# A change to a kernel

A Trainium2 kernel in Tile for eight cores. Each change is traced through the code before it is run; then its result is given, and at the end why.

## The inputs

From the reference program:

~~~python
kernel_name = 'mk_audio_tower_d1_tok_audfeat512_r4_913191'
~~~

The reference program's inputs, by name, type and shape, before any split over the cores:

~~~text
x: bfloat16 [16, 32, 750]
L0_tok_W_ve: bfloat16 [128, 32]
L0_tok_b_ve: bfloat16 [128]
L0_tok_W_lin: bfloat16 [128, 128]
L0_tok_b_lin: bfloat16 [128]
L0_attn_wq: bfloat16 [128, 128]
L0_attn_bq: bfloat16 [128]
L0_attn_wk: bfloat16 [128, 128]
L0_attn_bk: bfloat16 [128]
L0_attn_wv: bfloat16 [128, 128]
L0_attn_bv: bfloat16 [128]
L0_attn_wg: bfloat16 [128, 128]
L0_attn_bg: bfloat16 [128]
L0_ffn_Wr: bfloat16 [128, 8]
L0_ffn_W1: bfloat16 [8, 128, 512]
L0_ffn_b1: bfloat16 [8, 512]
L0_ffn_W2: bfloat16 [8, 512, 128]
L0_ffn_b2: bfloat16 [8, 128]
~~~

## The kernel

This version passes the check below.

~~~python
import numpy as np
import ml_dtypes
import concourse.bass as bass
from concourse import mybir
from concourse.libnrt import PhysicalAddress, logical_to_physical_core_id
from concourse.kernels.custom_comms.operand import get_peer_info
from concourse.kernels.custom_comms.mesh import tile_mesh_allgather_device, tile_mesh_alltoall_device
F32 = mybir.dt.float32
BF = mybir.dt.bfloat16
A = mybir.ActivationFunctionType
OP = mybir.AluOpType
X = mybir.AxisListType.X
GROUPS = [list(range(8))]
NB, T, E, H = 2, 750, 128, 8
C = 125
NCH = 6
NT = 12
CAP = 1024
ITERS = 26
SLOT = 64
def input_shard_spec():
    return {"x": (("core_a", "core_b", "hbm"), None, None)}
def _consts():
    gam = 1.0 - 2.0 ** (-5.0 - np.arange(H, dtype=np.float64))
    t = np.arange(T)
    hd = np.repeat(np.arange(H), 16)
    g = gam[hd]
    q = 0.25 * g[:, None] ** (-t[None, :].astype(np.float64))
    qt = np.zeros((128, 2, T))
    qt[hd % 2 == 0, 0] = q[hd % 2 == 0]
    qt[hd % 2 == 1, 1] = q[hd % 2 == 1]
    vt = np.zeros((128, NCH, 128))
    for n in range(NCH):
        vt[:C, n] = g[None, :] ** (n * C + np.arange(C)[:, None])
    eye = np.eye(128)
    cen = eye - 1.0 / 128
    bm = (hd[:, None] == hd[None, :]).astype(np.float64)
    f = np.concatenate([eye, cen, bm], axis=1).astype(np.float32)
    mask = np.zeros((128, C))
    mask[:C] = (np.arange(C)[:, None] >= np.arange(C)[None, :])
    incl = (np.arange(128)[:, None] <= np.arange(C)[None, :])
    iota = np.tile(np.arange(1, SLOT + 1), (128, 1))
    b = np.concatenate([eye, np.full((128, 128), 1.0 / 128), mask, incl, np.ones((128, C)), iota], axis=1).astype(ml_dtypes.bfloat16)
    return f, b, qt.reshape(128, -1).astype(np.float32), vt.reshape(128, -1).astype(np.float32)
def kernel(tc, ins, outs):
    nc = tc.nc
    out = outs[0]
    v, s, p, g = nc.vector, nc.scalar, nc.tensor, nc.gpsimd
    fc, bc_, qtab_np, vtab_np = _consts()
    d_fc = nc.inline_tensor(fc, name="c_f32")
    d_bc = nc.inline_tensor(bc_, name="c_bf16")
    d_qt = nc.inline_tensor(qtab_np, name="c_qt")
    d_vt = nc.inline_tensor(vtab_np, name="c_vt")
    with tc.sbuf_pool(name="cst", bufs=1) as cp, tc.sbuf_pool(name="wk", bufs=2) as wp:
        def ct(shape, dt, name):
            return cp.tile(shape, dt, name=name)
        xs = ct([64, T], BF, "xs")
        nc.sync.dma_start(out=xs[:], in_=ins["x"].rearrange("b c t -> (b c) t"))
        cb = ct([128, 381 + 2 * C + SLOT], BF, "cb")
        nc.scalar.dma_start(out=cb[:], in_=d_bc[:, :])
        cf = ct([128, 384], F32, "cf")
        nc.scalar.dma_start(out=cf[:], in_=d_fc[:, :])
        wn = ct([128, 5, 128], BF, "wn")
        for i, k in enumerate(["L0_tok_W_lin", "L0_attn_wq", "L0_attn_wk", "L0_attn_wv", "L0_attn_wg"]):
            nc.sync.dma_start(out=wn[:, i, :], in_=ins[k][:, :])
        wve = ct([128, 32], BF, "wve")
        nc.sync.dma_start(out=wve[:], in_=ins["L0_tok_W_ve"][:, :])
        cols = ct([128, 4], BF, "cols")
        for i, k in enumerate(["L0_tok_b_ve", "L0_tok_b_lin", "L0_attn_bq", "L0_attn_bk"]):
            nc.sync.dma_start(out=cols[:, i:i + 1], in_=ins[k].rearrange("(p o) -> p o", o=1))
        wr = ct([128, 8], BF, "wr")
        nc.sync.dma_start(out=wr[:], in_=ins["L0_ffn_Wr"][:, :])
        brow = ct([1, 384], BF, "brow")
        for i, k in enumerate(["L0_attn_bk", "L0_attn_bv", "L0_attn_bg"]):
            nc.sync.dma_start(out=brow[:, i * 128:(i + 1) * 128], in_=ins[k].rearrange("(o p) -> o p", o=1))
        qtab = ct([128, 2, T], F32, "qtab")
        nc.scalar.dma_start(out=qtab[:].rearrange("p a t -> p (a t)"), in_=d_qt[:, :])
        vtab = ct([128, NCH, 128], F32, "vtab")
        nc.scalar.dma_start(out=vtab[:].rearrange("p a t -> p (a t)"), in_=d_vt[:, :])
        w1 = ct([128, 8, 512], BF, "w1")
        w2 = ct([128, 8, 4, 128], BF, "w2")
        for e in range(8):
            nc.scalar.dma_start(out=w1[:, e, :], in_=ins["L0_ffn_W1"][e])
        for e in range(8):
            nc.scalar.dma_start(out=w2[:, e, :, :], in_=ins["L0_ffn_W2"][e].rearrange("(k p) d -> p k d", p=128))
        b1b = ct([128, 8, 4], BF, "b1b")
        for e in range(8):
            nc.gpsimd.dma_start(out=b1b[:, e, :], in_=ins["L0_ffn_b1"][e].rearrange("(k p) -> p k", p=128))
        b2b = ct([128, 8], BF, "b2b")
        nc.gpsimd.dma_start(out=b2b[:], in_=ins["L0_ffn_b2"].rearrange("e d -> d e"))
        every = ct([128, 8, 4, 384], BF, "every")
        g.memset(every[:].rearrange("p r g d -> p (r g d)").bitcast(F32), 0.0)
        identb = cb[:, 0:128]
        onesm = cb[:, 128:256]
        tri = cb[:, 256:381]
        incl = cb[:, 381:381 + C]
        oneb = cb[:, 381 + C:381 + 2 * C]
        iota = cb[:, 381 + 2 * C:381 + 2 * C + SLOT]
        identf = cf[:, 0:128]
        cenf = cf[:, 128:256]
        bmf = cf[:, 256:384]
        ones1 = ct([1, 128], BF, "ones1")
        v.memset(ones1[:], 1.0)
        wvef = ct([128, 2, 65], F32, "wvef")
        blf = ct([128, 65], F32, "blf")
        v.memset(wvef[:], 0.0)
        v.memset(blf[:], 0.0)
        for b in range(2):
            v.tensor_scalar(wvef[:, b, 32 * b:32 * b + 32], wve[:], 0.05, None, OP.mult)
            v.tensor_copy(wvef[:, b, 64:65], cols[:, 0:1])
        v.tensor_copy(blf[:, 64:65], cols[:, 1:2])
        bqk = ct([128, 2], F32, "bqk")
        v.tensor_copy(bqk[:], cols[:, 2:4])
        b1f = ct([128, 8, 4], F32, "b1f")
        g.tensor_copy(b1f[:], b1b[:])
        b2f = ct([128, 8], F32, "b2f")
        g.tensor_copy(b2f[:], b2b[:])
        wlinf = ct([128, 128], F32, "wlinf")
        v.tensor_copy(wlinf[:], wn[:, 0, :])
        wrf = ct([128, 8], F32, "wrf")
        v.tensor_copy(wrf[:], wr[:])
        wlt = ct([128, 256], F32, "wlt")
        w2b = ct([65, 2, 256], F32, "w2b")
        wT = ct([128, 4, 128], BF, "wT")
        wrc = ct([128, 8], F32, "wrc")
        with tc.psum_pool(name="pw", bufs=1) as pp:
            pt = pp.tile([128, 4, 128], BF, name="pt")
            for i in range(4):
                p.transpose(pt[:, i, :], wn[:, 1 + i, :], identb)
            v.tensor_copy(wT[:], pt[:])
            pl = pp.tile([128, 256], F32, name="pl")
            p.matmul(pl[:], lhsT=wlinf[:], rhs=cf[:, 0:256], start=True, stop=True)
            v.tensor_copy(wlt[:], pl[:])
            for b in range(2):
                p2 = pp.tile([65, 256], F32, name=f"p2{b}")
                p.matmul(p2[:], lhsT=wvef[:, b, :], rhs=wlt[:], start=True, stop=False)
                p.matmul(p2[:], lhsT=blf[:], rhs=cf[:, 0:256], start=False, stop=True)
                v.tensor_copy(w2b[:, b, :], p2[:])
            pr = pp.tile([128, 8], F32, name="pr")
            p.matmul(pr[:], lhsT=cenf, rhs=wrf[:], start=True, stop=True)
            v.tensor_copy(wrc[:], pr[:])
        d = ct([64, T], F32, "d")
        v.memset(d[:, 0:1], 0.0)
        v.tensor_tensor(d[:, 1:T], xs[:, 1:T], xs[:, 0:T - 1], OP.subtract)
        nine = ct([64, T], F32, "nine")
        g.memset(nine[:], 0.9)
        ini = ct([64, 1], F32, "ini")
        v.tensor_scalar(ini[:], d[:, T - 1:T], 10.0, None, OP.mult)
        sf = ct([64, T], F32, "sf")
        sb = ct([64, T], F32, "sb")
        v.tensor_tensor_scan(sf[:], nine[:], d[:], 0.0, OP.mult, OP.add)
        v.tensor_tensor_scan(sb[:, ::-1], nine[:], d[:, ::-1], ini[:], OP.mult, OP.add)
        sm = ct([65, T], F32, "sm")
        g.memset(sm[64:65, :], 1.0)
        v.tensor_tensor(sm[0:64, :], sf[:], sb[:], OP.add)
        eps = ct([128, 1], F32, "eps")
        v.memset(eps[:], 1e-5)
        xn = ct([128, 2, T], BF, "xn")
        qT = ct([128, 2, 2, T], BF, "qT")
        kT = ct([128, 2, T], BF, "kT")
        with tc.psum_pool(name="pl1", bufs=2) as pp:
            for b in range(2):
                for hf in range(2):
                    sl = slice(375 * hf, 375 * hf + 375)
                    ph = pp.tile([128, 375], F32, name="ph")
                    p.matmul(ph[:], lhsT=w2b[:, b, 128:256], rhs=sm[:, sl], start=True, stop=True)
                    sq = wp.tile([128, 375], BF, name="sq")
                    s.activation(sq[:], ph[:], A.Square)
                    pv = pp.tile([128, 375], F32, name="pv")
                    p.matmul(pv[:], lhsT=onesm, rhs=sq[:], start=True, stop=True)
                    rs = wp.tile([128, 375], F32, name="rs")
                    s.activation(rs[:], pv[:], A.Ln, bias=eps[:])
                    s.activation(rs[:], rs[:], A.Exp, scale=-0.5)
                    v.tensor_tensor(xn[:, b, sl], ph[:], rs[:], OP.mult)
                    pq = pp.tile([128, 375], F32, name="pq")
                    p.matmul(pq[:], lhsT=wT[:, 0, :], rhs=xn[:, b, sl], start=True, stop=True)
                    for eo in range(2):
                        v.scalar_tensor_tensor(qT[:, eo, b, sl], pq[:], bqk[:, 0:1], qtab[:, eo, sl], OP.add, OP.mult)
                    pk = pp.tile([128, 375], F32, name="pk")
                    p.matmul(pk[:], lhsT=wT[:, 1, :], rhs=xn[:, b, sl], start=True, stop=True)
                    s.activation(kT[:, b, sl], pk[:], A.Identity, bias=bqk[:, 1:2])
        kk = ct([128, NCH, 2, 128], BF, "kk")
        vv = ct([128, NCH, 2, 128], BF, "vv")
        gt = ct([128, NCH, 2, 128], F32, "gt")
        with tc.psum_pool(name="pkv", bufs=2) as pp:
            for n in range(NCH):
                pg = pp.tile([128, 2, 512], F32, name="pg")
                for b in range(2):
                    p.matmul(pg[:C, b, 0:384], lhsT=ones1[:, 0:C], rhs=brow[:], start=True, stop=False)
                    p.matmul(pg[:C, b, 0:384], lhsT=xn[:, b, n * C:(n + 1) * C],
                             rhs=wT[:, 1:4, :].rearrange("p a t -> p (a t)"), start=False, stop=True)
                s.copy(kk[:C, n], pg[:C, :, 0:128])
                th = wp.tile([128, 2, 128], F32, name="th")
                s.activation(th[:C], pg[:C, :, 256:384], A.Tanh, scale=0.5)
                v.tensor_tensor(vv[:C, n], pg[:C, :, 128:256], vtab[:C, n:n + 1, :].to_broadcast([C, 2, 128]), OP.mult)
                v.scalar_tensor_tensor(gt[:C, n], th[:C], 1.0, pg[:C, :, 256:384], OP.add, OP.mult)
        h2 = ct([128, NT, 128], F32, "h2")
        st6 = ct([128, NT, 6], F32, "st6")
        mv = ct([128, NT, 2], F32, "mv")
        with tc.psum_pool(name="pst", bufs=1) as pps, tc.psum_pool(name="po", bufs=1) as ppo, \
                tc.psum_pool(name="pkvs", bufs=1) as ppk:
            kvp = ppk.tile([128, 2, 128], F32, name="kvp")
            S = None
            for n in range(NCH - 1, -1, -1):
                cs = slice(n * C, (n + 1) * C)
                sm_t = []
                for gi in range(4):
                    ps = pps.tile([128, 2, 2, C], F32, name=f"ps{gi}")
                    r = slice(32 * gi, 32 * gi + 32)
                    for b in range(2):
                        p.matmul(ps[:C, b], lhsT=kT[r, b, cs], rhs=qT[r, :, b, cs], start=True, stop=True)
                    sT = wp.tile([128, 2, 2, C], BF, name=f"sT{gi}")
                    if gi < 2:
                        v.tensor_tensor(sT[:C].rearrange("p a b c -> p (a b) c"), ps[:C].rearrange("p a b c -> p (a b) c"),
                                        tri[:C].unsqueeze(1).to_broadcast([C, 4, C]), OP.mult)
                    else:
                        s.copy(sT[:C], ps[:C])
                        g.affine_select(sT[:C].rearrange("p a b c -> p (a b) c"), sT[:C].rearrange("p a b c -> p (a b) c"),
                                        pattern=[[0, 4], [-1, C]], compare_op=OP.is_ge, fill=0.0, base=0, channel_multiplier=1)
                    sm_t.append(sT)
                for b in range(2):
                    po = ppo.tile([128, 128], F32, name=f"po{b}")
                    first = True
                    if S is not None:
                        for eo in range(2):
                            p.matmul(po[:C], lhsT=qT[:, eo, b, cs], rhs=S[:, b, :], start=first, stop=False, skip_group_check=True)
                            first = False
                    for h in range(8):
                        p.matmul(po[:C, 16 * h:16 * h + 16], lhsT=sm_t[h // 2][:C, b, h % 2, :], rhs=vv[:C, n, b, 16 * h:16 * h + 16],
                                 start=first, stop=(h == 7), skip_group_check=True)
                        first = False
                    t = b * NCH + n
                    ph = ppo.tile([128, 128], F32, name="ph1")
                    p.matmul(ph[:C], lhsT=sm[:, cs], rhs=w2b[:, b, 0:128], start=True, stop=True)
                    u = wp.tile([128, 128], F32, name="u")
                    v.scalar_tensor_tensor(u[:C], po[:C], 0.5, gt[:C, n, b, :], OP.mult, OP.mult)
                    v.tensor_tensor(h2[:C, t, :], ph[:C], u[:C], OP.add)
                    v.bn_stats(st6[:C, t, :], h2[:C, t, :])
                    v.bn_aggr(mv[:C, t, :], st6[:C, t, :])
                if n > 0:
                    for b in range(2):
                        p.matmul(kvp[:, b, :], lhsT=kk[:C, n, b, :], rhs=vv[:C, n, b, :], start=(n == NCH - 1 and b == 0), stop=(n == 1),
                                 skip_group_check=True)
                    S = wp.tile([128, 2, 128], BF, name="S")
                    v.tensor_tensor(S[:], kvp[:], bmf.unsqueeze(1).to_broadcast([128, 2, 128]), OP.mult)
        lg = ct([128, 8, NT], F32, "lg")
        rs2 = ct([128, NT], F32, "rs2")
        xf = ct([128, NT, 128], BF, "xf")
        h2T = ct([128, NT, C], BF, "h2T")
        v.memset(lg[:], -1e30)
        s.activation(rs2[:C], mv[:C, :, 1], A.Ln, bias=eps[:C])
        s.activation(rs2[:C], rs2[:C], A.Exp, scale=-0.5)
        with tc.psum_pool(name="ptr", bufs=2) as pp:
            plg = pp.tile([128, NT, 8], F32, name="plg", bufs=1)
            for t0 in range(0, NT, 4):
                px = pp.tile([128, 4, C], F32, name="px")
                for k in range(4):
                    p.transpose(px[:, k, :], h2[:C, t0 + k, :], identf[:C, :C])
                hT = wp.tile([128, 4, C], F32, name="hT")
                s.copy(hT[:], px[:])
                g.tensor_copy(h2T[:, t0:t0 + 4, :], hT[:])
                for k in range(4):
                    p.matmul(plg[:C, t0 + k, :], lhsT=hT[:, k, :], rhs=wrc[:], start=True, stop=True)
            v.tensor_tensor(lg[:C].rearrange("p e t -> p t e"), plg[:C], rs2[:C].unsqueeze(2).to_broadcast([C, NT, 8]), OP.mult)
            for t in range(NT):
                v.tensor_scalar(xf[:C, t, :], h2[:C, t, :], mv[:C, t, 0:1], rs2[:C, t:t + 1], OP.subtract, OP.mult)
        le = ct([128, 8, NT], F32, "le")
        tile_mesh_alltoall_device(tc, le[:], lg[:], replica_groups=GROUPS)
        mx2 = ct([128, 2], F32, "mx2")
        v.tensor_reduce(mx2[:C, 0:1], le[:C], mybir.AxisListType.XY, OP.max)
        v.tensor_reduce(mx2[:C, 1:2], le[:C], mybir.AxisListType.XY, OP.min)
        v.tensor_scalar(mx2[:C, 1:2], mx2[:C, 1:2], -1.0, None, OP.mult)
        res = ct([128, 4], F32, "res")
        onesf = ct([128, 128], F32, "onesf")
        g.memset(onesf[:], 1.0)
        steps = ct([128, ITERS], F32, "steps")
        lo = ct([128, 1], F32, "lo")
        th_ = ct([128, 1], F32, "th_")
        cnt = ct([128, 1], F32, "cnt")
        dd = ct([128, 1], F32, "dd")
        scr = ct([128, 96], BF, "scr")
        with tc.psum_pool(name="pth", bufs=2) as pp:
            pm = pp.tile([2, 128], F32, name="pm")
            p.transpose(pm[:, :C], mx2[:C, :], identf[:C, :C])
            m2 = ct([2, 1], F32, "m2")
            v.tensor_reduce(m2[:], pm[:, :C], X, OP.max)
            dg = ct([2, 2], F32, "dg")
            v.tensor_scalar(dg[:], identf[:2, :2], m2[:], None, OP.mult)
            pb = pp.tile([128, 2], F32, name="pb")
            p.matmul(pb[:], lhsT=onesf[:2, :], rhs=dg[:], start=True, stop=True)
            mm = ct([128, 2], F32, "mm")
            v.tensor_copy(mm[:], pb[:])
            rng = ct([128, 1], F32, "rng")
            v.tensor_tensor(rng[:], mm[:, 0:1], mm[:, 1:2], OP.add)
            for k in range(ITERS):
                g.tensor_scalar(steps[:, k:k + 1], rng[:], 2.0 ** -(k + 1), 1.0, OP.mult, OP.mult)
            v.tensor_scalar(lo[:], mm[:, 1:2], -1.0, None, OP.mult)
            v.tensor_copy(res[:, 1:2], mm[:, 0:1])
            nm = ct([128, 1], F32, "nm")
            v.tensor_scalar(nm[:], mm[:, 0:1], -1.0, None, OP.mult)
            ex = ct([128, 96], F32, "ex")
            es = ct([128, 1], F32, "es")
            s.activation(ex[:C], le[:C].rearrange("p a b -> p (a b)"), A.Exp, bias=nm[:C], accum_out=es[:C])
            pe_ = pp.tile([128, 1], F32, name="pe_")
            p.matmul(pe_[:], lhsT=onesf[:C, :], rhs=es[:C], start=True, stop=True)
            v.reciprocal(res[:, 2:3], pe_[:])
            lef = le[:C].rearrange("p a b -> p (a b)")
            for k in range(ITERS):
                v.tensor_tensor(th_[:], lo[:], steps[:, k:k + 1], OP.add)
                v.tensor_scalar(scr[:C], lef, th_[:C], None, OP.is_ge, OP.add, accum_out=cnt[:C])
                pc = pp.tile([128, 1], F32, name="pc")
                p.matmul(pc[:], lhsT=onesf[:C, :], rhs=cnt[:C], start=True, stop=True)
                v.tensor_scalar(dd[:], pc[:], CAP - 0.5, steps[:, k:k + 1], OP.is_ge, OP.mult)
                v.tensor_tensor(lo[:], lo[:], dd[:], OP.add)
            v.tensor_copy(res[:, 0:1], lo[:])
            v.memset(res[:, 3:4], 0.0)
        allr = ct([128, 8, 4], F32, "allr")
        tile_mesh_allgather_device(tc, allr[:], res[:], "R p f -> S p R f", replica_groups=GROUPS)
        wt = ct([128, 8, NT], F32, "wt")
        mk = ct([128, 8, 4, 3], F32, "mk")
        mkb = ct([128, 8, 4, 3], BF, "mkb")
        cmb = ct([128, 8, 4, 3], BF, "cmb")
        wb = ct([128, 8, NT], BF, "wb")
        posb = ct([128, 8, NT], BF, "posb")
        mkf = mk[:].rearrange("p e g i -> p e (g i)")
        v.memset(cmb[:C, :, :, 0:1], 0.0)
        v.tensor_tensor(mkb[:C].rearrange("p e g i -> p e (g i)"), lg[:C], allr[:C, :, 0:1].to_broadcast([C, 8, NT]), OP.is_ge)
        v.tensor_copy(cmb[:C, :, :, 1:2], mkb[:C, :, :, 0:1])
        v.tensor_tensor(cmb[:C, :, :, 2:3], mkb[:C, :, :, 0:1], mkb[:C, :, :, 1:2], OP.add)
        v.tensor_tensor(wt[:C], lg[:C], allr[:C, :, 1:2].to_broadcast([C, 8, NT]), OP.subtract)
        s.activation(wt[:C], wt[:C], A.Exp)
        g.tensor_tensor(wb[:C], wt[:C], allr[:C, :, 2:3].to_broadcast([C, 8, NT]), OP.mult)
        P = ct([128, NT, 8, SLOT], BF, "P")
        Pw = ct([128, NT, 8, SLOT], BF, "Pw")
        PT = ct([128, 4, NT, C], BF, "PT")
        XT = ct([128, 8, 4, SLOT], BF, "XT")
        YT = ct([128, 4, 8, SLOT], BF, "YT")
        Y = ct([128, 4, 4, 128], BF, "Y")
        ob = ct([128, 4, 384], BF, "ob")
        v.memset(ob[:], 0.0)
        with tc.psum_pool(name="pf", bufs=1) as pp, tc.sbuf_pool(name="hp", bufs=2) as hp:
            pos = pp.tile([128, 96], F32, name="pos")
            p.matmul(pos[:C], lhsT=incl[:C], rhs=mkb[:C].rearrange("p e g i -> p (e g i)"), start=True, stop=False)
            p.matmul(pos[:C], lhsT=oneb[:C], rhs=cmb[:C].rearrange("p e g i -> p (e g i)"), start=False, stop=True)
            v.tensor_tensor(posb[:C].rearrange("p e t -> p (e t)"), pos[:C], mkb[:C].rearrange("p e g i -> p (e g i)"), OP.mult)
            for gr in range(4):
                pg = pp.tile([128, 512], F32, name="pg", bufs=2)
                for i in range(3):
                    t = gr * 3 + i
                    v.tensor_tensor(P[:C, t], posb[:C, :, t:t + 1].to_broadcast([C, 8, SLOT]),
                                    iota[:C].unsqueeze(1).to_broadcast([C, 8, SLOT]), OP.is_equal)
                    p.matmul(pg[:], lhsT=xf[:C, t, :], rhs=P[:C, t].rearrange("p e c -> p (e c)"), start=(i == 0), stop=(i == 2))
                v.tensor_copy(XT[:, :, gr, :], pg[:].rearrange("p (e c) -> p e c", e=8))
            for e in range(8):
                hh = hp.tile([128, 4, 256], BF, name="hh")
                xe = XT[:, e].rearrange("p g c -> p (g c)")
                for k in range(4):
                    pu = pp.tile([128, 256], F32, name="pu", bufs=2)
                    p.matmul(pu[:], lhsT=w1[:, e, k * 128:(k + 1) * 128], rhs=xe, start=True, stop=True)
                    s.activation(hh[:, k, :], pu[:], A.Gelu, bias=b1f[:, e, k:k + 1])
                py = pp.tile([128, 256], F32, name="py")
                for k in range(4):
                    p.matmul(py[:], lhsT=w2[:, e, k, :], rhs=hh[:, k, :], start=(k == 0), stop=(k == 3))
                v.tensor_scalar(YT[:, :, e, :], py[:].rearrange("p (g c) -> p g c", g=4), b2f[:, e:e + 1], None, OP.add)
                if e % 2:
                    j = e // 2
                    pyt = pp.tile([128, 4, 128], BF, name="pyt")
                    for gr in range(4):
                        p.transpose(pyt[:, gr, :], YT[:, gr, 2 * j:2 * j + 2, :].rearrange("p e c -> p (e c)"), identb)
                    v.tensor_copy(Y[:, :, j, :], pyt[:])
            for t in range(NT):
                g.tensor_tensor(Pw[:C, t], P[:C, t], wb[:C, :, t:t + 1].to_broadcast([C, 8, SLOT]), OP.mult)
                ppt = pp.tile([128, 4, 128], BF, name="ppt")
                for j in range(4):
                    p.transpose(ppt[:, j, :C], Pw[:C, t, 2 * j:2 * j + 2, :].rearrange("p e c -> p (e c)"), identb[:C, :C])
                v.tensor_copy(PT[:, :, t, :], ppt[:, :, :C])
            for gr in range(4):
                po = pp.tile([128, 512], F32, name="pg", bufs=2)
                for jj in range(3):
                    o = po[:C, 128 * jj:128 * jj + 128]
                    p.matmul(o, lhsT=h2T[:, 3 * gr:3 * gr + 3, :].rearrange("p t c -> p (t c)")[:, jj::3], rhs=identb, start=True, stop=False, skip_group_check=True)
                    for j in range(4):
                        p.matmul(o, lhsT=PT[:, j, 3 * gr:3 * gr + 3, :].rearrange("p t c -> p (t c)")[:, jj::3], rhs=Y[:, gr, j, :],
                                 start=False, stop=(j == 3), skip_group_check=True)
                v.tensor_copy(ob[:C, gr, :], po[:C, 0:384])
        with tc.collective(replica_groups=GROUPS, shared_outs=[every[:]], sems=4) as cc:
            for arm in tc.SwitchCoreId([mybir.EngineType.Pool], n=128):
                r = arm.logical % 8
                if r:
                    q = get_peer_info(arm.pa, PhysicalAddress.from_phys(logical_to_physical_core_id(arm.logical - r)))
                    for gr in range(4):
                        cc.remote_dma(every[:C, r, gr], ob[:C, gr], remote_sem=cc.sems[gr], pid=q.peer_pid,
                                      routing_id=q.peer_routing_id, dma_engine_mask=q.peer_dma_mask)
                else:
                    cc.wait_entry_barrier(synchronizes=[every[:]])
                    for gr in range(4):
                        cc.wait_inc(cc.sems[gr], 80, acquire=[every[:, :, gr]])
        for gr in range(4):
            o = out.rearrange("(r b) (h p q) d -> b h p r (q d)", b=2, h=2, q=3)[gr // 2, gr % 2]
            nc.scalar.dma_start(out=o[:, 0], in_=ob[:C, gr])
            nc.sync.dma_start(out=o[:, 1:8], in_=every[:C, 1:8, gr])
~~~

## The check

Each version is built for the chip and then run in the instruction-level simulator with its race detector on. The run must end, and the outputs must be finite and agree with the reference within bounds. A version can fail by a data race, a semaphore race, a deadlock, NaN or inf, wrong values, a read of memory that it has not written, or a refusal by the build. The simulator fills memory that was never written with NaN and refuses most reads of bytes that still belong to an earlier tile. Tile gives a tile its slot at its first write; tiles of one tag take their slots in the order in which the code first writes them, while other ready work may be reordered; a deadlock over slots is found when the kernel is built.

## Change 1, to the kernel above

~~~diff
--- before.py
+++ after.py
@@ -16,10 +16,18 @@
 NCH = 6
 NT = 12
 CAP = 1024
-ITERS = 26
 SLOT = 64
 def input_shard_spec():
     return {"x": (("core_a", "core_b", "hbm"), None, None)}
+LIM = 11.5
+GRID = [0.0, 0.6, 1.0, 1.3, 1.6, 2.0, 2.8]
+COARSE, FINE = 2, 5
+def _search_consts():
+    e = np.array([-LIM] + GRID + [LIM])
+    w = np.diff(e)
+    steps = [(j + 1) * 8.0 ** -(k + 1) for k in range(COARSE + FINE) for j in range(7)]
+    row = np.concatenate([GRID, w[:7], [-LIM], w[1:] - w[:-1], [w[0]], [CAP - 0.5] * 4, [2 * CAP - 1 - 8 * NT * C] * 3, steps])
+    return np.tile(row, (128, 1)).astype(np.float32)
 def _consts():
     gam = 1.0 - 2.0 ** (-5.0 - np.arange(H, dtype=np.float64))
     t = np.arange(T)
@@ -39,7 +47,7 @@
     mask = np.zeros((128, C))
     mask[:C] = (np.arange(C)[:, None] >= np.arange(C)[None, :])
     incl = (np.arange(128)[:, None] <= np.arange(C)[None, :])
-    iota = np.tile(np.arange(1, SLOT + 1), (128, 1))
+    iota = np.tile(np.repeat(np.arange(1, SLOT + 1), 8), (128, 1))
     b = np.concatenate([eye, np.full((128, 128), 1.0 / 128), mask, incl, np.ones((128, C)), iota], axis=1).astype(ml_dtypes.bfloat16)
     return f, b, qt.reshape(128, -1).astype(np.float32), vt.reshape(128, -1).astype(np.float32)
 def kernel(tc, ins, outs):
@@ -49,6 +57,8 @@
     fc, bc_, qtab_np, vtab_np = _consts()
     d_fc = nc.inline_tensor(fc, name="c_f32")
     d_bc = nc.inline_tensor(bc_, name="c_bf16")
+    sc_np = _search_consts()
+    d_sc = nc.inline_tensor(sc_np, name="c_sc")
     d_qt = nc.inline_tensor(qtab_np, name="c_qt")
     d_vt = nc.inline_tensor(vtab_np, name="c_vt")
     with tc.sbuf_pool(name="cst", bufs=1) as cp, tc.sbuf_pool(name="wk", bufs=2) as wp:
@@ -56,7 +66,7 @@
             return cp.tile(shape, dt, name=name)
         xs = ct([64, T], BF, "xs")
         nc.sync.dma_start(out=xs[:], in_=ins["x"].rearrange("b c t -> (b c) t"))
-        cb = ct([128, 381 + 2 * C + SLOT], BF, "cb")
+        cb = ct([128, 381 + 2 * C + 8 * SLOT], BF, "cb")
         nc.scalar.dma_start(out=cb[:], in_=d_bc[:, :])
         cf = ct([128, 384], F32, "cf")
         nc.scalar.dma_start(out=cf[:], in_=d_fc[:, :])
@@ -73,6 +83,8 @@
         brow = ct([1, 384], BF, "brow")
         for i, k in enumerate(["L0_attn_bk", "L0_attn_bv", "L0_attn_bg"]):
             nc.sync.dma_start(out=brow[:, i * 128:(i + 1) * 128], in_=ins[k].rearrange("(o p) -> o p", o=1))
+        sc = ct([128, sc_np.shape[1]], F32, "sc")
+        nc.gpsimd.dma_start(out=sc[:], in_=d_sc[:, :])
         qtab = ct([128, 2, T], F32, "qtab")
         nc.scalar.dma_start(out=qtab[:].rearrange("p a t -> p (a t)"), in_=d_qt[:, :])
         vtab = ct([128, NCH, 128], F32, "vtab")
@@ -95,7 +107,7 @@
         tri = cb[:, 256:381]
         incl = cb[:, 381:381 + C]
         oneb = cb[:, 381 + C:381 + 2 * C]
-        iota = cb[:, 381 + 2 * C:381 + 2 * C + SLOT]
+        iota = cb[:, 381 + 2 * C:381 + 2 * C + 8 * SLOT]
         identf = cf[:, 0:128]
         cenf = cf[:, 128:256]
         bmf = cf[:, 256:384]
@@ -139,6 +151,17 @@
             pr = pp.tile([128, 8], F32, name="pr")
             p.matmul(pr[:], lhsT=cenf, rhs=wrf[:], start=True, stop=True)
             v.tensor_copy(wrc[:], pr[:])
+            wsq = ct([128, 8], F32, "wsq")
+            v.tensor_tensor(wsq[:], wrc[:], wrc[:], OP.mult)
+            onesf = ct([128, 128], F32, "onesf")
+            g.memset(onesf[:], 1.0)
+            monesf = ct([128, 128], F32, "monesf")
+            g.memset(monesf[:], -1.0)
+            pn = pp.tile([128, 8], F32, name="pn")
+            p.matmul(pn[:], lhsT=onesf[:], rhs=wsq[:], start=True, stop=True)
+            wnrm = ct([128, 8], F32, "wnrm")
+            s.activation(wnrm[:], pn[:], A.Ln)
+            s.activation(wnrm[:], wnrm[:], A.Exp, scale=0.5)
         d = ct([64, T], F32, "d")
         v.memset(d[:, 0:1], 0.0)
         v.tensor_tensor(d[:, 1:T], xs[:, 1:T], xs[:, 0:T - 1], OP.subtract)
@@ -243,11 +266,13 @@
                                  skip_group_check=True)
                     S = wp.tile([128, 2, 128], BF, name="S")
                     v.tensor_tensor(S[:], kvp[:], bmf.unsqueeze(1).to_broadcast([128, 2, 128]), OP.mult)
-        lg = ct([128, 8, NT], F32, "lg")
+        lg = ct([128, 8, NT + 1], F32, "lg")
+        lgl = lg[:C, :, 0:NT]
         rs2 = ct([128, NT], F32, "rs2")
         xf = ct([128, NT, 128], BF, "xf")
         h2T = ct([128, NT, C], BF, "h2T")
         v.memset(lg[:], -1e30)
+        v.tensor_copy(lg[:, :, NT:NT + 1], wnrm[:].unsqueeze(2))
         s.activation(rs2[:C], mv[:C, :, 1], A.Ln, bias=eps[:C])
         s.activation(rs2[:C], rs2[:C], A.Exp, scale=-0.5)
         with tc.psum_pool(name="ptr", bufs=2) as pp:
@@ -261,128 +286,158 @@
                 g.tensor_copy(h2T[:, t0:t0 + 4, :], hT[:])
                 for k in range(4):
                     p.matmul(plg[:C, t0 + k, :], lhsT=hT[:, k, :], rhs=wrc[:], start=True, stop=True)
-            v.tensor_tensor(lg[:C].rearrange("p e t -> p t e"), plg[:C], rs2[:C].unsqueeze(2).to_broadcast([C, NT, 8]), OP.mult)
+            v.tensor_tensor(lgl.rearrange("p e t -> p t e"), plg[:C], rs2[:C].unsqueeze(2).to_broadcast([C, NT, 8]), OP.mult)
             for t in range(NT):
                 v.tensor_scalar(xf[:C, t, :], h2[:C, t, :], mv[:C, t, 0:1], rs2[:C, t:t + 1], OP.subtract, OP.mult)
-        le = ct([128, 8, NT], F32, "le")
+        le = ct([128, 8, NT + 1], F32, "le")
         tile_mesh_alltoall_device(tc, le[:], lg[:], replica_groups=GROUPS)
-        mx2 = ct([128, 2], F32, "mx2")
-        v.tensor_reduce(mx2[:C, 0:1], le[:C], mybir.AxisListType.XY, OP.max)
-        v.tensor_reduce(mx2[:C, 1:2], le[:C], mybir.AxisListType.XY, OP.min)
-        v.tensor_scalar(mx2[:C, 1:2], mx2[:C, 1:2], -1.0, None, OP.mult)
-        res = ct([128, 4], F32, "res")
-        onesf = ct([128, 128], F32, "onesf")
-        g.memset(onesf[:], 1.0)
-        steps = ct([128, ITERS], F32, "steps")
+        lev = le[:C, :, 0:NT]
+        nrm = le[:, 0, NT:NT + 1]
         lo = ct([128, 1], F32, "lo")
-        th_ = ct([128, 1], F32, "th_")
-        cnt = ct([128, 1], F32, "cnt")
-        dd = ct([128, 1], F32, "dd")
-        scr = ct([128, 96], BF, "scr")
-        with tc.psum_pool(name="pth", bufs=2) as pp:
-            pm = pp.tile([2, 128], F32, name="pm")
-            p.transpose(pm[:, :C], mx2[:C, :], identf[:C, :C])
-            m2 = ct([2, 1], F32, "m2")
-            v.tensor_reduce(m2[:], pm[:, :C], X, OP.max)
-            dg = ct([2, 2], F32, "dg")
-            v.tensor_scalar(dg[:], identf[:2, :2], m2[:], None, OP.mult)
-            pb = pp.tile([128, 2], F32, name="pb")
-            p.matmul(pb[:], lhsT=onesf[:2, :], rhs=dg[:], start=True, stop=True)
-            mm = ct([128, 2], F32, "mm")
-            v.tensor_copy(mm[:], pb[:])
-            rng = ct([128, 1], F32, "rng")
-            v.tensor_tensor(rng[:], mm[:, 0:1], mm[:, 1:2], OP.add)
-            for k in range(ITERS):
-                g.tensor_scalar(steps[:, k:k + 1], rng[:], 2.0 ** -(k + 1), 1.0, OP.mult, OP.mult)
-            v.tensor_scalar(lo[:], mm[:, 1:2], -1.0, None, OP.mult)
-            v.tensor_copy(res[:, 1:2], mm[:, 0:1])
-            nm = ct([128, 1], F32, "nm")
-            v.tensor_scalar(nm[:], mm[:, 0:1], -1.0, None, OP.mult)
-            ex = ct([128, 96], F32, "ex")
-            es = ct([128, 1], F32, "es")
-            s.activation(ex[:C], le[:C].rearrange("p a b -> p (a b)"), A.Exp, bias=nm[:C], accum_out=es[:C])
-            pe_ = pp.tile([128, 1], F32, name="pe_")
-            p.matmul(pe_[:], lhsT=onesf[:C, :], rhs=es[:C], start=True, stop=True)
-            v.reciprocal(res[:, 2:3], pe_[:])
-            lef = le[:C].rearrange("p a b -> p (a b)")
-            for k in range(ITERS):
-                v.tensor_tensor(th_[:], lo[:], steps[:, k:k + 1], OP.add)
-                v.tensor_scalar(scr[:C], lef, th_[:C], None, OP.is_ge, OP.add, accum_out=cnt[:C])
-                pc = pp.tile([128, 1], F32, name="pc")
-                p.matmul(pc[:], lhsT=onesf[:C, :], rhs=cnt[:C], start=True, stop=True)
-                v.tensor_scalar(dd[:], pc[:], CAP - 0.5, steps[:, k:k + 1], OP.is_ge, OP.mult)
-                v.tensor_tensor(lo[:], lo[:], dd[:], OP.add)
-            v.tensor_copy(res[:, 0:1], lo[:])
-            v.memset(res[:, 3:4], 0.0)
-        allr = ct([128, 8, 4], F32, "allr")
-        tile_mesh_allgather_device(tc, allr[:], res[:], "R p f -> S p R f", replica_groups=GROUPS)
-        wt = ct([128, 8, NT], F32, "wt")
-        mk = ct([128, 8, 4, 3], F32, "mk")
-        mkb = ct([128, 8, 4, 3], BF, "mkb")
-        cmb = ct([128, 8, 4, 3], BF, "cmb")
-        wb = ct([128, 8, NT], BF, "wb")
-        posb = ct([128, 8, NT], BF, "posb")
-        mkf = mk[:].rearrange("p e g i -> p e (g i)")
-        v.memset(cmb[:C, :, :, 0:1], 0.0)
-        v.tensor_tensor(mkb[:C].rearrange("p e g i -> p e (g i)"), lg[:C], allr[:C, :, 0:1].to_broadcast([C, 8, NT]), OP.is_ge)
-        v.tensor_copy(cmb[:C, :, :, 1:2], mkb[:C, :, :, 0:1])
-        v.tensor_tensor(cmb[:C, :, :, 2:3], mkb[:C, :, :, 0:1], mkb[:C, :, :, 1:2], OP.add)
-        v.tensor_tensor(wt[:C], lg[:C], allr[:C, :, 1:2].to_broadcast([C, 8, NT]), OP.subtract)
-        s.activation(wt[:C], wt[:C], A.Exp)
-        g.tensor_tensor(wb[:C], wt[:C], allr[:C, :, 2:3].to_broadcast([C, 8, NT]), OP.mult)
-        P = ct([128, NT, 8, SLOT], BF, "P")
-        Pw = ct([128, NT, 8, SLOT], BF, "Pw")
+        wid = ct([128, 1], F32, "wid")
+        th = ct([128, 7], F32, "th")
+        cnt = ct([128, 7], F32, "cnt")
+        pas = ct([128, 8], F32, "pas")
+        pas2 = ct([128, 8], F32, "pas2")
+        num = ct([128, 1], F32, "num")
+        gs = ct([128, 16], F32, "gs")
+        jst = ct([128, COARSE + FINE, 7], F32, "jst")
+        res = ct([128, 2, 4], F32, "res")
+        allr = ct([128, 2, 8, 4], F32, "allr")
+        v.memset(res[:], 0.0)
+        v.memset(pas[:], 1.0)
+        cvec = sc[:, 23:30]
+        P = ct([128, NT, SLOT, 8], BF, "P")
+        Pw = ct([128, NT, SLOT, 8], BF, "Pw")
         PT = ct([128, 4, NT, C], BF, "PT")
         XT = ct([128, 8, 4, SLOT], BF, "XT")
-        YT = ct([128, 4, 8, SLOT], BF, "YT")
+        YT = ct([128, 4, 4, SLOT, 2], BF, "YT")
         Y = ct([128, 4, 4, 128], BF, "Y")
         ob = ct([128, 4, 384], BF, "ob")
         v.memset(ob[:], 0.0)
+        wt = ct([128, 8, NT], F32, "wt")
+        mk = ct([128, 8, NT], F32, "mk")
+        mkb = ct([128, 8, 4, 3], BF, "mkb")
+        cmb = ct([128, 8, 4, 3], BF, "cmb")
+        wb = ct([128, NT, 8], BF, "wb")
+        posm = ct([128, NT, 8], F32, "posm")
+        posb = ct([128, NT, 8], BF, "posb")
+        cmx = ct([128, 1], F32, "cmx")
+        cmi = ct([128, 1], mybir.dt.int32, "cmi")
         with tc.psum_pool(name="pf", bufs=1) as pp, tc.sbuf_pool(name="hp", bufs=2) as hp:
-            pos = pp.tile([128, 96], F32, name="pos")
-            p.matmul(pos[:C], lhsT=incl[:C], rhs=mkb[:C].rearrange("p e g i -> p (e g i)"), start=True, stop=False)
-            p.matmul(pos[:C], lhsT=oneb[:C], rhs=cmb[:C].rearrange("p e g i -> p (e g i)"), start=False, stop=True)
-            v.tensor_tensor(posb[:C].rearrange("p e t -> p (e t)"), pos[:C], mkb[:C].rearrange("p e g i -> p (e g i)"), OP.mult)
-            for gr in range(4):
-                pg = pp.tile([128, 512], F32, name="pg", bufs=2)
-                for i in range(3):
-                    t = gr * 3 + i
-                    v.tensor_tensor(P[:C, t], posb[:C, :, t:t + 1].to_broadcast([C, 8, SLOT]),
-                                    iota[:C].unsqueeze(1).to_broadcast([C, 8, SLOT]), OP.is_equal)
-                    p.matmul(pg[:], lhsT=xf[:C, t, :], rhs=P[:C, t].rearrange("p e c -> p (e c)"), start=(i == 0), stop=(i == 2))
-                v.tensor_copy(XT[:, :, gr, :], pg[:].rearrange("p (e c) -> p e c", e=8))
-            for e in range(8):
-                hh = hp.tile([128, 4, 256], BF, name="hh")
-                xe = XT[:, e].rearrange("p g c -> p (g c)")
-                for k in range(4):
-                    pu = pp.tile([128, 256], F32, name="pu", bufs=2)
-                    p.matmul(pu[:], lhsT=w1[:, e, k * 128:(k + 1) * 128], rhs=xe, start=True, stop=True)
-                    s.activation(hh[:, k, :], pu[:], A.Gelu, bias=b1f[:, e, k:k + 1])
-                py = pp.tile([128, 256], F32, name="py")
-                for k in range(4):
-                    p.matmul(py[:], lhsT=w2[:, e, k, :], rhs=hh[:, k, :], start=(k == 0), stop=(k == 3))
-                v.tensor_scalar(YT[:, :, e, :], py[:].rearrange("p (g c) -> p g c", g=4), b2f[:, e:e + 1], None, OP.add)
-                if e % 2:
+            pq = pp.tile([128, 512], F32, name="pq")
+            def count(k, plan):
+                ns = sum(c != "s" for c in plan)
+                for jj, c in enumerate(plan):
+                    scr = hp.tile([128, 8, NT], BF, name="scr" + c)
+                    if c == "s":
+                        s.activation(scr[:C], lev, A.Sign, bias=th[:C, jj:jj + 1], scale=-1.0, accum_out=cnt[:C, jj:jj + 1])
+                    else:
+                        v.tensor_scalar(scr[:C], lev, th[:C, jj:jj + 1], None, OP.is_ge, OP.add, accum_out=cnt[:C, jj:jj + 1])
+                pc = pq[:, 8 * (k % 2):8 * (k % 2) + 7]
+                p.matmul(pc[:, 0:ns], lhsT=onesf[:C, :], rhs=cnt[:C, 0:ns], start=True, stop=True, skip_group_check=True)
+                p.matmul(pc[:, ns:7], lhsT=monesf[:C, :], rhs=cnt[:C, ns:7], start=True, stop=True, skip_group_check=True)
+                return pc
+            def uniform(k, plan):
+                v.tensor_scalar(th[:], jst[:, k], lo[:], None, OP.add)
+                pc = count(k, plan)
+                v.scalar_tensor_tensor(pas2[:, 0:7], pc, 1.0, cvec, OP.mult, OP.is_ge, accum_out=num[:])
+                v.scalar_tensor_tensor(lo[:], num[:], jst[:, k, 0:1], lo[:], OP.mult, OP.add)
+            v.tensor_scalar(th[:], sc[:, 0:7], nrm, None, OP.mult)
+            v.tensor_scalar(gs[:], sc[:, 7:23], nrm, None, OP.mult)
+            pc = count(1, "vvvvsss")
+            v.tensor_tensor(pas[:, 0:7], pc, cvec, OP.is_ge)
+            v.scalar_tensor_tensor(pas2[:], pas[:], 1.0, gs[:, 8:16], OP.mult, OP.mult, accum_out=wid[:])
+            v.scalar_tensor_tensor(pas2[:], pas[:], 1.0, gs[:, 0:8], OP.mult, OP.mult, accum_out=lo[:])
+            v.tensor_scalar(jst[:].rearrange("p k j -> p (k j)"), sc[:, 30:], wid[:], None, OP.mult)
+            for k in range(COARSE):
+                uniform(k, "vvvvsss")
+            v.tensor_copy(res[:, 0, 0:1], lo[:])
+            tile_mesh_allgather_device(tc, allr[:, 0], res[:, 0], "R p f -> S p R f", replica_groups=GROUPS)
+            v.memset(cmb[:C, :, :, 0:1], 0.0)
+            mkv = mkb[:C].rearrange("p e g i -> p e (g i)")
+            v.tensor_tensor(mkv, lgl, allr[:C, 0, :, 0:1].to_broadcast([C, 8, NT]), OP.is_ge)
+            v.tensor_copy(cmb[:C, :, :, 1:2], mkb[:C, :, :, 0:1])
+            v.tensor_tensor(cmb[:C, :, :, 2:3], mkb[:C, :, :, 0:1], mkb[:C, :, :, 1:2], OP.add)
+            pos = pq[:, 128:224]
+            p.matmul(pos[:C], lhsT=incl[:C], rhs=mkb[:C].rearrange("p e g i -> p (e g i)"), start=True, stop=False, skip_group_check=True)
+            p.matmul(pos[:C], lhsT=oneb[:C], rhs=cmb[:C].rearrange("p e g i -> p (e g i)"), start=False, stop=True, skip_group_check=True)
+            v.tensor_tensor(posb[:C].rearrange("p t e -> p e t"), pos[:C].rearrange("p (e t) -> p e t", e=8), mkv, OP.mult)
+            def gather():
+                for gr in range(4):
+                    pg = pp.tile([128, 512], F32, name="pg", bufs=3)
+                    for i in range(3):
+                        t = gr * 3 + i
+                        v.tensor_tensor(P[:C, t], iota[:C].rearrange("p (c e) -> p c e", e=8),
+                                        posb[:C, t:t + 1, :].to_broadcast([C, SLOT, 8]), OP.is_equal)
+                        p.matmul(pg[:], lhsT=xf[:C, t, :], rhs=P[:C, t].rearrange("p c e -> p (c e)"), start=(i == 0), stop=(i == 2))
+                    s.copy(XT[:, :, gr, :], pg[:].rearrange("p (c e) -> p e c", e=8))
+            def experts():
+                for e in range(8):
+                    hh = hp.tile([128, 4, 256], BF, name="hh")
+                    xe = XT[:, e].rearrange("p g c -> p (g c)")
+                    for k in range(4):
+                        pu = pp.tile([128, 256], F32, name="pu", bufs=3)
+                        p.matmul(pu[:], lhsT=w1[:, e, k * 128:(k + 1) * 128], rhs=xe, start=True, stop=True)
+                        s.activation(hh[:, k, :], pu[:], A.Gelu, bias=b1f[:, e, k:k + 1])
+                    py = pp.tile([128, 256], F32, name="py")
+                    for k in range(4):
+                        p.matmul(py[:], lhsT=w2[:, e, k, :], rhs=hh[:, k, :], start=(k == 0), stop=(k == 3))
                     j = e // 2
-                    pyt = pp.tile([128, 4, 128], BF, name="pyt")
-                    for gr in range(4):
-                        p.transpose(pyt[:, gr, :], YT[:, gr, 2 * j:2 * j + 2, :].rearrange("p e c -> p (e c)"), identb)
-                    v.tensor_copy(Y[:, :, j, :], pyt[:])
-            for t in range(NT):
-                g.tensor_tensor(Pw[:C, t], P[:C, t], wb[:C, :, t:t + 1].to_broadcast([C, 8, SLOT]), OP.mult)
-                ppt = pp.tile([128, 4, 128], BF, name="ppt")
-                for j in range(4):
-                    p.transpose(ppt[:, j, :C], Pw[:C, t, 2 * j:2 * j + 2, :].rearrange("p e c -> p (e c)"), identb[:C, :C])
-                v.tensor_copy(PT[:, :, t, :], ppt[:, :, :C])
-            for gr in range(4):
-                po = pp.tile([128, 512], F32, name="pg", bufs=2)
-                for jj in range(3):
-                    o = po[:C, 128 * jj:128 * jj + 128]
-                    p.matmul(o, lhsT=h2T[:, 3 * gr:3 * gr + 3, :].rearrange("p t c -> p (t c)")[:, jj::3], rhs=identb, start=True, stop=False, skip_group_check=True)
+                    v.tensor_scalar(YT[:, j, :, :, e % 2], py[:].rearrange("p (g c) -> p g c", g=4), b2f[:, e:e + 1], None, OP.add)
+                    if e % 2:
+                        pyt = pp.tile([128, 512], F32, name="pg", bufs=3)[:].bitcast(BF).rearrange("p (g d) -> p g d", d=128)
+                        for gr in range(4):
+                            p.transpose(pyt[:, gr, :], YT[:, j, gr].rearrange("p c e -> p (c e)"), identb)
+                        v.tensor_copy(Y[:, :, j, :], pyt[:, 0:4])
+            def combine(first):
+                for t in range(NT):
+                    en = g if t % 2 else v
+                    en.tensor_tensor(Pw[:C, t], P[:C, t], wb[:C, t:t + 1, :].to_broadcast([C, SLOT, 8]), OP.mult)
+                    ppt = pp.tile([128, 512], F32, name="pg", bufs=3)[:].bitcast(BF).rearrange("p (g d) -> p g d", d=128)
                     for j in range(4):
-                        p.matmul(o, lhsT=PT[:, j, 3 * gr:3 * gr + 3, :].rearrange("p t c -> p (t c)")[:, jj::3], rhs=Y[:, gr, j, :],
-                                 start=False, stop=(j == 3), skip_group_check=True)
-                v.tensor_copy(ob[:C, gr, :], po[:C, 0:384])
+                        p.transpose(ppt[:, j, :C], Pw[:C, t, :, 2 * j:2 * j + 2], identb[:C, :C])
+                    v.tensor_copy(PT[:, :, t, :], ppt[:, 0:4, :C])
+                for gr in range(4):
+                    po = pp.tile([128, 512], F32, name="pg", bufs=3)
+                    for jj in range(3):
+                        o = po[:C, 128 * jj:128 * jj + 128]
+                        if first:
+                            p.matmul(o, lhsT=h2T[:, 3 * gr:3 * gr + 3, :].rearrange("p t c -> p (t c)")[:, jj::3], rhs=identb,
+                                     start=True, stop=False, skip_group_check=True)
+                        for j in range(4):
+                            p.matmul(o, lhsT=PT[:, j, 3 * gr:3 * gr + 3, :].rearrange("p t c -> p (t c)")[:, jj::3], rhs=Y[:, gr, j, :],
+                                     start=(j == 0 and not first), stop=(j == 3), skip_group_check=True)
+                    if first:
+                        v.tensor_copy(ob[:C, gr, :], po[:C, 0:384])
+                    else:
+                        v.tensor_tensor(ob[:C, gr, :], ob[:C, gr, :], po[:C, 0:384], OP.add)
+            gather()
+            experts()
+            for k in range(COARSE, COARSE + FINE):
+                uniform(k, "vvvvsss")
+            mx1 = ct([128, 1], F32, "mx1")
+            m2 = ct([1, 1], F32, "m2")
+            nm = ct([128, 1], F32, "nm")
+            ex = ct([128, 8, NT], F32, "ex")
+            es = ct([128, 1], F32, "es")
+            v.tensor_reduce(mx1[:C], lev, mybir.AxisListType.XY, OP.max)
+            p.transpose(pq[0:1, 256:256 + C], mx1[:C, :], identf[:C, :C])
+            v.tensor_reduce(m2[:], pq[0:1, 256:256 + C], X, OP.max)
+            p.matmul(pq[:, 400:401], lhsT=onesf[0:1, :], rhs=m2[:], start=True, stop=True, skip_group_check=True)
+            v.tensor_copy(res[:, 1, 1:2], pq[:, 400:401])
+            v.tensor_scalar(nm[:], res[:, 1, 1:2], -1.0, None, OP.mult)
+            s.activation(ex[:C], lev, A.Exp, bias=nm[:C], accum_out=es[:C])
+            p.matmul(pq[:, 402:403], lhsT=onesf[:C, :], rhs=es[:C], start=True, stop=True, skip_group_check=True)
+            v.reciprocal(res[:, 1, 2:3], pq[:, 402:403])
+            v.tensor_copy(res[:, 1, 0:1], lo[:])
+            tile_mesh_allgather_device(tc, allr[:, 1], res[:, 1], "R p f -> S p R f", replica_groups=GROUPS)
+            v.tensor_tensor(wt[:C], lgl, allr[:C, 1, :, 1:2].to_broadcast([C, 8, NT]), OP.subtract)
+            v.tensor_tensor(mk[:C], lgl, allr[:C, 1, :, 0:1].to_broadcast([C, 8, NT]), OP.is_ge)
+            v.tensor_tensor(mk[:C], mk[:C], allr[:C, 1, :, 2:3].to_broadcast([C, 8, NT]), OP.mult)
+            s.activation(wt[:C], wt[:C], A.Exp)
+            v.tensor_tensor(wb[:C].rearrange("p t e -> p e t"), wt[:C], mk[:C], OP.mult)
+            combine(True)
         with tc.collective(replica_groups=GROUPS, shared_outs=[every[:]], sems=4) as cc:
             for arm in tc.SwitchCoreId([mybir.EngineType.Pool], n=128):
                 r = arm.logical % 8
~~~

### Trace

1. Hunks in diff order.
- Constants: `ITERS` goes; `GRID`, `_search_consts` arrive; `iota` becomes 512 wide, slot-major.
- `sc` is loaded on the gpsimd queue; `cb` widens.
- `lg` and `le` get a 13th column carrying the norm.
- Bisection is replaced by an 8-way search in bank `pq`: two coarse rounds, an allgather into `allr[:, 0]`, dispatch and experts, five fine rounds, then an allgather into `allr[:, 1]`.
- `P`, `Pw`, `YT`, `posb`, `wb` are re-laid; PSUM tags become `pq`, `pg` (3), `pu` (3), `py`.

2. Constant offsets. `cb` is 381 + 250 + 512 = 1143 columns; the numpy side is 128+128+125+125+125+512 = 1143. The `sc` row: grid 0:7, `w[:7]` 7:14, `-LIM` 14, seven differences 15:22, `w[0]` 22, thresholds 23:30, steps 30:79. `sc[:, 30:]` is 49 wide, and `jst` holds 7 × 7 = 49. These agree.

3. First bracket. Suppose the first m grid points pass. `pas[:, 7]` stays 1 from the memset, so `lo` sums `-LIM` and w[0..m-1], giving edge e[m]. `wid` sums w[0] and m differences, giving w[m]. Both are scaled by `nrm` through `gs`. This needs the `accum_out` of `scalar_tensor_tensor` to add. The Trainium skill describes accumulation in fused DVE ops but does not say which reduction this form uses; it stays a small risk.

4. Does a Sign count mean the same as a compare count? Sign(th − x) sums to N − 2·count, with N = 8·12·125 = 12000. `monesf` makes it 2·count − 12000, and the threshold is 2047 − 12000, hence count ≥ 1024. The four DVE columns use ≥ 1023.5. A tie contributes zero to the sign sum, so it moves at most one exact tie.

5. Trips. `count(1, ...)` writes `pq` columns 8:15, then k = 0 writes 0:7, k = 1 writes 8:15, and k = 6 writes 0:7. Columns 0:4 take `onesf`, 4:7 `monesf`. `cnt[:C]` has all seven columns written before the matmuls read 125 rows. Each round multiplies the step by 1/8; after seven, the bracket is w·8^-7, about 1.4e-7 of the norm for w = 0.3, close to the old bisection. |logit| ≤ sqrt(128)·norm = 11.31·norm, inside 11.5.

6. Norm path. `pn` sums squares over partitions, and Ln followed by Exp at 0.5 gives the root. `lg[:, :, NT:NT+1]` receives it on all 128 partitions, after the memset. The exchange puts expert e's value in `le[:, 0, 12]` on core e. Rows 125–127 of that column are therefore defined, so `th` and `lo` are finite on 128 rows. The −1e30 rows are excluded by `[:C]`.

7. Shared bank: can a fine-round matmul with `start=True` fall between the two `pos` matmuls? A start clears the bits of the whole bank on the quadrants that it writes, here all four, as the Trainium skill's PSUM page states, so the second `pos` matmul would then overwrite. Fine thresholds do not depend on the first allgather, so the danger is plausible. Yet `pos` and `pc` are slices of one tile `pq`. Tile serializes a DVE and a PE access to the same bank of one tensor, so the fine matmul, later in code, follows the DVE read in `v.tensor_tensor(posb[:C]...pos[:C]...)`, which follows both `pos` matmuls. The same dependency puts the `pos` matmuls after the last coarse read. That closes both the accumulation loss and a PE/DVE bank collision.

8. Two starts per `pc`: the second clears bits only, not the data in columns 0:4, and nothing accumulates there later. The max transpose at 256:381 and single matmuls at 400 and 402 also follow closed groups.

9. PSUM space. `pq` 1 + `pg` 3 + `pu` 3 + `py` 1 = 8 banks exactly. Pool `pw` holds `pt`, `pl`, `p20`, `p21`, `pr`, `pn`: six.

10. Tag order of `pg`: four gather tiles, four `pyt`, twelve `ppt`, four `po`. Each is fully evacuated by `s.copy` or `v.tensor_copy` without needing a later `pg`, so three slots cannot deadlock. `scrv`, `scrs` and `hh` rotate two slots; `scrv` and `scrs` are never read, and `hh` has immediate consumers.

11. Layout. `iota` at c·8+e is c+1; `P[:C, t]` is [C, 64, 8] against `posb[:C, t:t+1, :]` broadcast. `pg` columns are (c e), and `XT[:, :, gr, :]` reads them as e, c. `YT[:, j, :, :, e % 2]` flattens to row 2c + parity. `Pw[:C, t, :, 2 * j:2 * j + 2]` also runs c then parity, so PT and Y agree row for row.

12. Is that `Pw` slice legal for a transpose? It is [125, 64, 2], strides 8 and 1, not mergeable to one dim; the old operand was flat. An operand is a start plus step/count pairs, and the output [128, 125] matches 64·2 columns. Whether the builder checks for two dims is not printed. The bf16 view of a 2 KiB tile gives 8 × 128; the row of 125 outputs is odd, and the Trainium skill says a paired transpose write zeroes the half-word after it. That is column 125 of the same 128-wide slot, not read by `ppt[:, 0:4, :C]`.

13. Masks. The coarse `lo` never exceeds the final one, so the coarse set includes the final set; extras get `mk` = 0 in `wb`. About 0.005 norm of extra width adds roughly ten tokens over 96 groups, little pressure on 64 slots. Positions above 256 round in bf16 but never to 64 or less.

14. Collectives. The two allgathers use disjoint halves of `res` and `allr`; `res` is zeroed whole and column 3 is defined. Later local writes touch `res[:, 1]` only. Helper internals are unseen, though calls remain in the same order on every core. Tiles `cmx` and `cmi` are never written or read.

15. Operands. Each DVE op has at most one PSUM input; GpSimd's odd-t products touch SBUF only. Removed names (`steps`, `th_`, `dd`) have no remaining reader. SBUF growth is about 3 KiB, mostly of `cb`, `sc`, `monesf` and scratch.

16. Weighing: no printed line yields a certain fault. The riskiest access is the shared `pq` bank, closed by the `posb` read of `pos`. Remaining doubt lies in the 3-D transpose operand and the accumulator's reduction. The forecast is a pass.

Verdict before the run: it passes the check (chance of passing: 75 in 100).

### Result

The version was refused by the build.

~~~text
AssertionError: matmul: the stationary operand (lhsT) lowers to [[6144, 125], [8, 64], [1, 2]], which must be a [K, M] pattern with exactly one free dimension (got 3 dims including the partition dim); slice or rearrange lhsT so its free dims merge (the compiler back end: "RHS AP can only have one free dimension")
~~~

## Trying a fix

The build rejects the stationary operand of a matmul, here the input of the transpose in `combine`. Step 12 raised this doubt but left it open. `Pw` rows hold 12 · 64 · 8 = 6144 elements, so `Pw[:C, t, :, 2 * j:2 * j + 2]` gives the message's 125 partitions, 64 slots at step 8 and 2 experts at step 1. Two steps of 1 end at 2, not 8, so the free dims cannot merge. The slot-major relayout of `Pw` set this off. A repair that keeps one transpose per `j` must supply 128 columns at one step and the same row order in `Y`. Taking every fourth flat column from j gives experts j and j + 4 for each slot, so `YT` must pair them alike. This keeps the new layout of `P`, `Pw` and `wb`.

~~~diff
--- before.py
+++ after.py
@@ -384,7 +384,7 @@
                     for k in range(4):
                         p.matmul(py[:], lhsT=w2[:, e, k, :], rhs=hh[:, k, :], start=(k == 0), stop=(k == 3))
-                    j = e // 2
-                    v.tensor_scalar(YT[:, j, :, :, e % 2], py[:].rearrange("p (g c) -> p g c", g=4), b2f[:, e:e + 1], None, OP.add)
-                    if e % 2:
+                    j = e % 4
+                    v.tensor_scalar(YT[:, j, :, :, e // 4], py[:].rearrange("p (g c) -> p g c", g=4), b2f[:, e:e + 1], None, OP.add)
+                    if e >= 4:
                         pyt = pp.tile([128, 512], F32, name="pg", bufs=3)[:].bitcast(BF).rearrange("p (g d) -> p g d", d=128)
                         for gr in range(4):
@@ -397,5 +397,5 @@
                     ppt = pp.tile([128, 512], F32, name="pg", bufs=3)[:].bitcast(BF).rearrange("p (g d) -> p g d", d=128)
                     for j in range(4):
-                        p.transpose(ppt[:, j, :C], Pw[:C, t, :, 2 * j:2 * j + 2], identb[:C, :C])
+                        p.transpose(ppt[:, j, :C], Pw[:C, t].rearrange("p c e -> p (c e)")[:, j::4], identb[:C, :C])
                     v.tensor_copy(PT[:, :, t, :], ppt[:, 0:4, :C])
                 for gr in range(4):
~~~

Column j + 4m, with m = 2c + h, is slot c of expert j + 4h, and `YT[:, j, gr]` flattens to the same 2c + h. The operand is 125 partitions by 128 columns at step 4, one free dim. The four `pyt` tiles now come at experts 4 to 7, after both halves are written, so tag counts and PSUM space stay. The remaining risk is a hidden fault in the search's accumulators or the second allgather. A pass is likelier. Chance of passing: 76 in 100.

The patched version passed the check.

The patched version passed the check; it was not run on a chip. The patch cures the fault for the check and keeps the layouts of `P`, `Pw` and `wb`. It gives up the early transposes into `pyt`: the first now comes at expert 4 instead of expert 1. Storing `Pw` with the expert pair outside the slots is another possible place. The run tests the two hunks together, neither alone.

## Why change 1 failed

The rule comes from the message: in a matmul or transpose without a `perf_mode`, as all are here, the free dims of the stationary operand must merge into exactly one free dimension, whatever other operands may have. The starting kernel stored `Pw` as `[128, NT, 8, SLOT]` and sliced `Pw[:C, t, 2 * j:2 * j + 2, :]`. There the steps were 64 and 1 with an inner count of 64, so the pair merged into one run of 128.

On a chip. The build refuses this version, so no program exists and nothing reaches a chip.

The trace in hindsight. Step 12 reached the exact place: "It is [125, 64, 2], strides 8 and 1, not mergeable to one dim; the old operand was flat." It then argued from the general start-plus-step/count form of an operand and ended on "Whether the builder checks for two dims is not printed", and step 16 filed the operand under remaining doubt. The untested assumption was that the stationary side accepts as many free dims as any other operand. The code gave a warning: other stationary operands, such as `YT[:, j, gr].rearrange("p c e -> p (c e)")` and the `[:, jj::3]` slices, have one free dim, while this call lost its `rearrange` in the change. The `[:, jj::3]` slices also show the form that the patched version uses, one step over a flattened row.

Step 11 checked that the element order agreed with `Y`, which was correct but does not make the operand legal. Step 13 miscounted with "96 groups": slots are numbered per expert and per `gr` of three tiles, so one expert has 4 · 8 = 32 groups over the eight cores; this did not bear on the refusal.

To carry over. When a change re-lays a tile that is sliced as the stationary operand of a matmul or transpose, compute the slice's step and count per free dim and confirm that they merge into one: outer step = inner count × inner step.
